# A change to a kernel

A Trainium2 kernel in raw Bass. Each change is traced through the code before it is run; then its result is given, and at the end why.

## The inputs

From the reference program:

~~~python
kernel_name = 'mk_gnn_ffn_d1_gnn_r32_e16d57'
~~~

The reference program's inputs, by name, type and shape:

~~~text
x: float32 [3125, 256]
src: int32 [53125]
dst: int32 [53125]
edge_attr_4: float32 [53125, 4]
L0_gnn_mlp_w: float32 [5, 512, 256]
L0_gnn_mlp_b: float32 [5, 256]
L0_gnn_ew1: float32 [5, 1, 128]
L0_gnn_ew2: float32 [5, 3, 128]
L0_gnn_bn_g: float32 [5, 256]
L0_gnn_bn_b: float32 [5, 256]
L0_ffn_Wg: float32 [256, 8]
L0_ffn_bg: float32 [8]
L0_ffn_bias: float32 [8]
L0_ffn_W1: float32 [8, 256, 512]
L0_ffn_b1: float32 [8, 512]
L0_ffn_W2: float32 [8, 512, 256]
L0_ffn_b2: float32 [8, 256]
~~~

## The kernel

This version passes the check below. Parts that the changes do not touch are left out, as marked.

~~~python
import concourse.bass as bass
from concourse import mybir
from contextlib import ExitStack
F32 = mybir.dt.float32
I32 = mybir.dt.int32
U32 = mybir.dt.uint32
I16 = mybir.dt.int16
U8 = mybir.dt.uint8
BF16 = mybir.dt.bfloat16
F16 = mybir.dt.float16
F8 = mybir.dt.float8e4
SIZE = {F32: 4, I32: 4, U32: 4, I16: 2, U8: 1, BF16: 2, F16: 2, F8: 1}
ALU = mybir.AluOpType
ACT = mybir.ActivationFunctionType
XYZ = mybir.AxisListType.X
N = 3125
D = 256
E = 53125
L = 5
P = 125
NT = N // P
H = D // 128
CH = 128
NCH = 416
NB = 4
CB = NCH // NB
U = 8
W = 50
NW = (N + W - 1) // W
LANES = NW + NT
PAIRS = (NW + 1) // 2
MAX_FIRST = NCH - U
MAX_TURNS = (NCH + U - 1) // U
NCHP = NCH + U
DST_PAD = 3500
FIELDS = 5
GROUPS = (NT + FIELDS - 1) // FIELDS
assert GROUPS * FIELDS == NT
GW = GROUPS * W
PW = 2 * W
# ... lines 41 to 47 stand in the diff
BIG = 1000.0
CQ = 500
COLS = [(q, min(CQ, N - q)) for q in range(0, N, CQ)]
NQ = len(COLS)
PARTS = 3
K4 = PARTS * PARTS * 4
# ... lines 54 to 56 left out
LB = 16
NLB = NCH // LB
SLOTS = 5
# ... lines 60 to 65 stand in the diff
TT = 128
J = (2 * N + NE * (TT - 1)) // TT
XB = 4
assert J % XB == 0
def gnn_ffn_program(nc, x, src, dst, edge_attr, mlp_w, mlp_b, ew1, ew2, bn_g, bn_b,
                    wg, bg, gbias, w1, b1, w2, b2, out):
    ctx = ExitStack()
    with ctx:
        base = (nc.sbuf_base + 31) // 32 * 32
        class Region:
            def __init__(self, start):
                self.at = start
            def __call__(self, name, shape, dt):
                n = SIZE[dt]
                for s in shape[1:]:
                    n *= s
                t = nc.alloc_sbuf_tensor_at(name, shape, dt, offset=base + self.at)
                self.at = (self.at + n + 31) // 32 * 32
                assert base + self.at <= nc.sbuf_usable_end, name
                return t
        def sem(name):
            return ctx.enter_context(nc.semaphore(name))
        bank = [ctx.enter_context(nc.psum_tensor(f"bank{i}", [128, 512], F32)) for i in range(8)]
        keep = Region(0)
        at = keep("at", [P, NT * N], F8)
        hT_at = keep.at
        hT = keep("hT", [128, H, N], F32)
        dinvB_at = keep.at
        dinvB = keep("dinvB", [128, N], F32)
        s4T = keep("s4T", [K4, N], BF16)
        keep.at = (dinvB_at + 2 * 4 * N + 31) // 32 * 32
        maskK = keep("maskK", [K4, PARTS], F32)
        ident = keep("ident", [128, 128], F32)
        ones = keep("ones", [128, 128], F32)
        dinvP = keep("dinvP", [P, NT], F32)
        dstE = keep("dstE", [128, NCHP], F32)
# ... lines 102 to 105 left out
        xstart = keep.at
        r = Region(xstart)
        aggT = r("aggT", [128, H, N], F32)
        w_at = r.at
        wcur = r("wcur", [128, 2 * H, D], F32)
        wraw = r("wraw", [128, 2 * H, D], F32)
# ... lines 112 to 118 stand in the diff
        prm = r("prm", [128, 3, H], F32)
        zst = r("zst", [128, H, NQ, 6], F32)
        zmv = r("zmv", [128, H, 2], F32)
        cf = r("cf", [128, 6, H], F32)
        cfi = r("cfi", [128, 2, H], I32)
# ... lines 124 to 136 stand in the diff
        negI = r("negI", [128, 128], BF16)
# ... lines 138 to 150 stand in the diff
        dsrc = r("dsrc", [128, NCH], F32)
        slrow = [r(f"slrow{i}", [128, LB * CH], I16) for i in range(2)]
        ohT = r("ohT", [P, 2, LB * CH], BF16)
        assert r.at <= w_at
        r = Region(encI_at)
# ... lines 156 to 167 stand in the diff
        eaC = r("eaC", [CB, NB, CH * 4], F32)
        dstC = r("dstC", [CB, NB, CH], F32)
# ... lines 170 to 173 left out
        tg = r("tg", [128, NCH], F32)
        powI = r("powI", [128, NCH], I32)
# ... lines 176 to 188 left out
        xmv = r("xmv", [P, NT, 2], F32)
        xve = r("xve", [P, NT], F32)
# ... lines 191 to 207 stand in the diff
        dtile = r("dtile", [128, NCH], I16)
        dplace = r("dplace", [128, NCH], I16)
        iotaL = r("iotaL", [128, P, 2], I16)
# ... lines 211 to 214 left out
        drem = r("drem", [P, 2, NT], F32)
        assert r.at <= m_at + NT * 2 * D * SIZE[F16]
# ... lines 217 to 230 stand in the diff
        b2B = r("b2B", [128, NE, D], F32)
        b1T = r("b1T", [128, NE, FK], F32)
        ohR_at = r.at
        ohR = r("ohR", [P, NT, TT], F32)
        after = r.at
# ... lines 236 to 285 left out
        after = r.at
# ... lines 287 to 297 left out
        iota8 = r("iota8", [P, NE], F32)
        iotaJ = r("iotaJ", [P, J], F32)
# ... lines 300 to 305 stand in the diff
        gix = r("gix", [128, U], I32)
        grow = r("grow", [128, U, 2, D], F16)
        gsel = r("gsel", [128, U, P + 1], BF16)
# ... lines 309 to 317 left out
        s_eaE = sem("s_eaE")
# ... lines 319 to 328 left out
        s_xn = sem("s_xn")
        s_xT = sem("s_xT")
        s_xTe = sem("s_xTe")
# ... lines 332 to 335 left out
        s_now = [sem(f"s_now{r}") for r in range(2)]
        s_oh = [sem(f"s_oh{r}") for r in range(2)]
        s_free = [sem(f"s_free{r}") for r in range(2)]
        s_cnt = sem("s_cnt")
        s_enc = sem("s_enc")
        s_nib = sem("s_nib")
        s_xf = sem("s_xf")
        s_at = sem("s_at")
# ... lines 344 to 346 left out
        s_ohT = sem("s_ohT")
        s_ohM = sem("s_ohM")
# ... lines 349 to 357 stand in the diff
        s_s4K = sem("s_s4K")
        s_s4T = sem("s_s4T")
        s_s4Te = sem("s_s4Te")
# ... lines 361 to 367 left out
        s_lo = sem("s_lo")
        s_agg = sem("s_agg")
        s_agge = sem("s_agge")
# ... lines 371 to 382 left out
        s_gr = [[sem(f"s_gr{l}_{j}") for j in range(U // 2)] for l in range(L)]
# ... lines 384 to 389 left out
        s_apart = sem("s_apart")
# ... lines 391 to 434 left out
        def tail_dmas(sp, tile, dram, width, s):
            full = (NB - 1) * CB * CH
            last = (CB - 1) * CH
            sp.dma_start(tile[:, 0:NB - 1, :], dram[0:full * width].rearrange("(b p e) -> p b e", b=NB - 1, p=CB)).then_inc(s, 16)
            sp.wait_ge(s_mem, 1)
# ... lines 440 to 446 stand in the diff
        def chunk_of(first, i):
            return nc.s_assert_within(first + U * i, 0, NCH - 1, skip_runtime_bounds_check_because="a window's turns start before its last chunk")
        def first_chunk(eng, w):
            return eng.value_load(rng[0:1, bass.ds(w, 1)], min_val=0, max_val=MAX_FIRST)
        def turns(eng, w):
            return eng.value_load(rng[0:1, bass.ds(LANES + w, 1)], min_val=1, max_val=MAX_TURNS)
        def turns_before(eng, w, least=0):
            return eng.value_load(rng[0:1, bass.ds(2 * LANES + w, 1)], min_val=least, max_val=NW * MAX_TURNS)
# ... lines 455 to 459 left out
        def nought(n):
            return zeros[:, 0:1].to_broadcast([128, n])
        def dense_after(w):
            done = 0
            for v in range(w + 1):
                ready = NT * H * max((v - 3) // (CQ // W), 0)
                done = min(done + DENSE_W, ready, DENSE)
            return done
        def gather_pool(pool):
            pool.wait_ge(s_flag, 1)
            with pool.If(pool.value_load(flag[0:1, 0:1], min_val=0, max_val=1) == 1):
                total = all_turns(pool)
                for l in range(L):
                    pool.wait_ge(s_lo, NT * (l + 1))
                    if l == 0:
                        pool.wait_ge(s_agg, H * NQ)
                    pool.dma_start(m_dram.rearrange("(t p) c -> p t c", p=P), m[:, :, :, :].rearrange("p t k c -> p t (k c)")).then_inc(s_md, 16)
                    pool.wait_ge(s_md, 16 * (l + 1))
                    with pool.Fori(0, NT) as t:
                        first, mine, before = tile_turns(pool, t)
# ... lines 480 to 491 left out
        def gather_dve(dve, l):
# ... lines 493 to 497 left out
            with dve.Fori(0, NT) as t:
                first, mine, before = tile_turns(dve, t)
# ... lines 500 to 513 left out
        def gather_pe(pe, l):
            total = all_turns(pe)
            with pe.Fori(0, NT) as t:
                first, mine, before = tile_turns(pe, t)
# ... lines 518 to 533 left out
        def load_layer(sp, l):
            row = lambda a: a[bass.ds(l, 1), :]
            sp.dma_start(wraw[:, :, :], mlp_w[bass.ds(l, 1), :, :].rearrange("a (k p) c -> p (a k) c", p=128)).then_inc(s_w, 16)
            with nc.allow_non_contiguous_dma(reason="a few values for each channel"):
                for n, a in enumerate((mlp_b, bn_g, bn_b)):
                    sp.dma_start(prm[:, n, :], row(a).rearrange("a (h p) -> p (a h)", p=128)).then_inc(s_w, 16)
                sp.dma_start(ewT[:, 0, 3:4], ew1[bass.ds(l, 1), :, :].rearrange("a j c -> c (a j)")).then_inc(s_w, 16)
                sp.dma_start(ewT[:, 1, 0:3], ew2[bass.ds(l, 1), :, :].rearrange("a j c -> c (a j)")).then_inc(s_w, 16)
        LOADS = 6
        def m_rows_dve(dve, base):
            for t in range(NT):
                dve.wait_ge(s_hi, base(NT) + t + 1)
                dve.scalar_tensor_tensor(m[:, t, 1, :], bank[t % 4][0:P, 0:D], dinvP[:, t:t + 1], m[:, t, 0, :],
                                         ALU.mult, ALU.subtract).then_inc(s_lo, 1)
        def m_rows_act(act, base, normalise=None):
            if normalise:
                normalise(0)
            for t in range(NT):
# ... lines 552 to 554 left out
                act.activation(m[:, t, 0, :], bank[t % 4][0:P, 0:D], ACT.Copy, scale=dinvP[:, t:t + 1]).then_inc(s_hi, 1)
        def row_pe(pe, base, prev, t):
            if prev and t % (CQ // P) == 0:
                pe.wait_ge(s_h, prev(NQ) + t // (CQ // P) + 1)
            if t >= 4:
                pe.wait_ge(s_lo, base(NT) + t - 3)
# ... lines 561 to 577 stand in the diff
                last = pe.matmul(bank[3][0:K4, 0:D], ewK[:, h, :], wraw[:, H + h, :], start=h == 0, stop=h == H - 1)
            last.then_inc(s_ewp, 1)
        EW_STEPS = 8
        def attributes_dve(dve, base):
            dve.wait_ge(s_ewp, base(1) + 1)
            n = [0]
            def step(ins):
                n[0] += 1
                ins.then_inc(s_ew, 1)
                dve.wait_ge(s_ew, base(EW_STEPS) + n[0])
# ... lines 588 to 597 left out
            dve.sem_inc(s_ewm, 1)
        def aggregate_pe(pe, base, prev, l):
            gathers = pe.value_load(flag[0:1, 0:1], min_val=0, max_val=1)
            with pe.If(gathers == 1):
                for t in range(NT):
                    row_pe(pe, base, prev, t)
                pe.wait_ge(s_lo, base(NT) + NT)
                pe.sem_inc(s_apart, 1)
# ... lines 606 to 659 left out
            def step(ins):
                count[0] += 1
                ins.then_inc(s_ls, 1)
                dve.wait_ge(s_ls, base(LAYER_STEPS) + count[0])
# ... lines 664 to 924 left out
        def experts_pe(pe):
# ... lines 926 to 988 left out
            def across(j, u):
                pe.wait_ge(s_h1c, j + 1)
                for k in range(FK):
                    last = pe.transpose(bank[4 + u][:, k * TT:(k + 1) * TT], h1[:, u, k * 128:(k + 1) * 128], ident[:, :])
                last.then_inc(s_hT, 1)
# ... lines 994 to 1059 left out
        def _(pool):
            done = [0]
            def step(ins):
                done[0] += 1
                ins.then_inc(s_po, 1)
                pool.wait_ge(s_po, done[0])
# ... lines 1066 to 1094 left out
        def _(dve):
            done = [0]
            def step(ins):
                done[0] += 1
                ins.then_inc(s_dv, 1)
                dve.wait_ge(s_dv, done[0])
# ... lines 1101 to 1116 left out
            dve.tensor_copy(cmmB[:, :, :], cmm[:, :, :].rearrange("p a b -> p (a b)").unsqueeze(2).to_broadcast([CB, 2 * NB, LANES])).then_inc(s_edges, 1)
# ... lines 1118 to 1120 left out
            dve.scalar_tensor_tensor(slC[:, :, :].rearrange("p b e -> p (b e)"), tb[0:CB, :], float(-P), sc, ALU.mult, ALU.add).then_inc(s_slC, 1)
            dve.wait_ge(s_tp, 8)
            srcE = ta[:, 0:NCH]
            step(dve.memset(srcX[:, NCH:NCHP], 0))
# ... lines 1125 to 1134 stand in the diff
            step(dve.tensor_copy(dtile[:, :], srcE))
            step(dve.scalar_tensor_tensor(dplace[:, :], srcE, float(-P), dstE[:, 0:NCH], ALU.mult, ALU.add))
# ... lines 1137 to 1151 stand in the diff
            rounded(rowK[:, 0:1], rowK[:, 0:1], rowK[:, 1:2])
            for a in range(PARTS):
                dve.tensor_scalar(maskK[:, a:a + 1], rowK[:, 0:1], float(a), None, ALU.is_equal)
            isT, first_dst, width = (lane[:, n:n + 1] for n in (1, 2, 3))
# ... lines 1156 to 1179 left out
            for lanes in (slice(0, NW, 2), slice(1, NW, 2), slice(NW, LANES)):
                mine = rngf[:, 1, lanes]
                step(dve.tensor_tensor_scan(rngf[:, 2, lanes], ones[0:1, 0:mine.shape[1]], mine, 0.0, ALU.mult, ALU.add))
            step(dve.tensor_copy(rng[:, 3 * LANES:3 * LANES + 1], rngf[:, 2, LANES - 1:LANES]))
            dve.tensor_tensor(rng[:, 2 * LANES:3 * LANES], rngf[:, 2, :], rngf[:, 1, :], ALU.subtract).then_inc(s_rng, 1)
            def by_pairs(a, width):
                n = a.shape[1] // 2
                return a.rearrange("p (c k) -> p c k", k=2).unsqueeze(2).to_broadcast([128, n, width, 2])
            def to_all(a, n):
                return a.unsqueeze(1).to_broadcast([128, n, a.shape[1], 2])
# ... lines 1190 to 1196 stand in the diff
                    for n in range(NT):
                        last = dve.bn_stats(xst[:, n, :], xin[:, n, :])
# ... lines 1199 to 1211 left out
                dve.tensor_tensor(ohL[:, b % 2, :, :, :], to_all(iotaL[:, :, :], HB // 2), by_pairs(dplace[:, c:c + HB], P), ALU.is_equal).then_inc(s_hist, 1)
            dve.wait_ge(s_eaE, 4)
            dve.wait_ge(s_sld, 16)
            dve.tensor_tensor(ohM[:, :, :, :], to_all(iotaT2[:, :, :], NCH // 2), by_pairs(s16[:, :], NT), ALU.not_equal).then_inc(s_ohM, 1)
# ... lines 1216 to 1218 left out
            dve.sem_inc(s_var, 1)
# ... lines 1220 to 1229 left out
            dve.sem_inc(s_dpart, 1)
            def sources(b):
# ... lines 1232 to 1234 left out
                dve.tensor_scalar(ohT[:, b % 2, :], slrow[b % SLOTS][0:P, :], iotaP[0:P, :], None, ALU.is_equal).then_inc(s_ohT, 1)
            def low_half(t):
                dve.wait_ge(s_hi, t + 1)
# ... lines 1238 to 1337 stand in the diff
            dve.tensor_scalar(flag[:, :], bank[0][0:1, 0:1], float(E), None, ALU.not_equal).then_inc(s_flag, 1)
            dve.wait_ge(s_flag, 1)
# ... lines 1340 to 1353 left out
        def _(act):
            for j in range(4):
                act.wait_ge(s_tp, 9 + j)
                act.activation(eaE[:, :, j], bank[2 + j][:, 0:NCH], ACT.Copy).then_inc(s_eaE, 1)
            act.wait_ge(s_var, 1)
            act.activation(xsd[:, :], xve[:, :], ACT.Sqrt).then_inc(s_std, 1)
            act.wait_ge(s_xf, 1)
            def normal(t):
# ... lines 1362 to 1410 stand in the diff
                m_rows_act(act, base, normalise_act(act, prev, False))
                linear_act(act, base)
# ... lines 1413 to 1420 left out
        def _(pe):
            pe.wait_ge(s_mem, 2)
            for n, tile in enumerate((dstC, srcC)):
                pe.wait_ge(s_edges, n + 1)
                for b in range(NB):
                    pe.transpose(bank[n][:, b * CB:(b + 1) * CB], tile[:, b, :], ident[0:CB, 0:CB]).then_inc(s_tp, 1)
# ... lines 1427 to 1436 left out
            for j in range(4):
                for b in range(NB):
                    last = pe.transpose(bank[2 + j][:, b * CB:(b + 1) * CB], eaC[:, b, j:j + 4 * (CH - 1) + 1:4], ident[0:CB, 0:CB])
# ... lines 1440 to 1450 stand in the diff
                for j in range(HB):
# ... lines 1452 to 1462 stand in the diff
            pe.wait_ge(s_ohM, 1)
            pe.wait_ge(s_negI, 1)
            for b in range(NLB):
                pe.wait_ge(s_ohT, b + 1)
                if b >= 2:
                    pe.wait_ge(s_ds, b - 1)
                out_b = bank[b % 2][:, 0:LB * NT]
                pe.matmul(out_b.rearrange("p (a c t) -> p a c t", c=2, t=NT), negI[:, :], ohM[:, b * LB // 2:(b + 1) * LB // 2, :, :].rearrange("p a t c -> p a c t"),
                          start=True, stop=False)
                for c in range(LB):
# ... lines 1473 to 1502 stand in the diff
                for unit in range(done, n):
# ... lines 1504 to 1540 stand in the diff
            pe.matmul(bank[0][0:1, 0:1], ones[0:P, 0:1], bad[:, :], start=True, stop=True).then_inc(s_flagp, 1)
            pe.wait_ge(s_flag, 1)
# ... lines 1543 to 1556 left out
def kernel(**inputs):
# ... lines 1558 to 1562 left out
    for name in INPUTS:
        a = np.ascontiguousarray(inputs[name])
        arrays["in_" + name] = a
        args.append(nc.dram_tensor("in_" + name, a.shape, mybir.dt.from_np(a.dtype), kind="ExternalInput").ap())
    out = nc.dram_tensor("out_rows", (N + TT, D), F32, kind="ExternalOutput").ap()
    gnn_ffn_program(nc, *args, out)
    done = run_bass_kernel_spmd(nc, [arrays], core_ids=[0])
    return done.results[0]["out_rows"][:N]
~~~

## The check

Each version is built for the chip and then run in the instruction-level simulator with its race detector on. The run must end, and the outputs must be finite and agree with the reference within bounds. A version can fail by a data race, a semaphore race, a deadlock, NaN or inf, wrong values, a read of memory that it has not written, or a refusal by the build. The simulator fills memory that was never written with NaN and refuses most reads of bytes that still belong to an earlier tile.

## Change 1, to the kernel above

~~~diff
--- before.py
+++ after.py
@@ -41,7 +41,6 @@
 HB = 26
 NHB = NCH // HB
 X_AT = 4
-ACROSS_AT = 7
 NIBBLES = 0x0F0F0F
 KEY = 3584
 MAGIC = 12582912.0
@@ -60,6 +59,11 @@
 SLAB = NCH // 2
 DENSE = H * NQ * NT
 DENSE_W = 6
+SB = CQ // W
+BT = CQ // P
+ROWS = 14
+LATE = 8
+LATE_COLS = LATE // H * CQ
 NE = 8
 F = 512
 FK = F // 128
@@ -112,7 +116,7 @@
         ewm = r("ewm", [K4, D], BF16)
         ewp = r("ewp", [K4, PARTS, D], BF16)
         ewr = r("ewr", [K4, 2, D], F32)
-        r.at = max(r.at, (w_at + NCHP * 12 * SIZE[BF16] + 31) // 32 * 32)
+        r.at = max(r.at, (w_at + NCHP * ROWS * SIZE[BF16] + 31) // 32 * 32)
         w_end = r.at
         ewT = r("ewT", [128, H, 4], F32)
         ewK = r("ewK", [128, H, K4], F32)
@@ -124,13 +128,9 @@
         inv = r("inv", [128, H], F32)
         m_at = r.at
         m = r("m", [P, NT, 2, D], F16)
-        dst3 = r("dst3", [128, NCHP], I16)
-        key16 = r("key16", [128, NCHP], I16)
-        slpow = r("slpow", [128, 2, NCHP], BF16)
-        nowK = r("nowK", [128, 2, U], I16)
-        nowT = r("nowT", [128, 2, 2, U], BF16)
-        nowD = r("nowD", [128, 2, U], I16)
-        nowW = r("nowW", [128, 2, U, 12], BF16)
+        kd = r("kd", [128, 2, NCHP], I16)
+        nowKD = r("nowKD", [128, 2, 2, U], I16)
+        now = r("now", [128, 2, ROWS, U], BF16)
         iotaP = r("iotaP", [128, 1], F32)
         zeros = r("zeros", [128, 128], BF16)
         rng = r("rng", [1, 3 * LANES + 1], I32)
@@ -138,13 +138,16 @@
         iotaD0 = r("iotaD0", [128, P + 1], I16)
         iotaD = r("iotaD", [128, P + 1], I16)
         iotaS = r("iotaS", [128, 128, 2], BF16)
+        iotaD2 = r("iotaD2", [128, W, 2], I16)
         sums = r("sums", [P, PAIRS * FIELDS], F32)
         bad = r("bad", [P, 1], F32)
-        encB = r("encB", [P, 2, GROUPS * PW], I32)
+        encB = r("encB", [P, GROUPS * PW], I32)
+        s4r = r("s4r", [12, CQ], F32)
+        ohD_1 = r("ohD_1", [128, U // 2, W, 2], BF16)
         r = Region((dinvB_at + 4 * N + 31) // 32 * 32 + (2 * N + 31) // 32 * 32)
         encI_at = r.at
         encI = r("encI", [P, 2, GROUPS * PW], I32)
-        iotaK = r("iotaK", [128, GW, 2], I16)
+        ohS_1 = r("ohS_1", [128, U // 2, 128, 2], BF16)
         assert r.at <= dinvB_at + 2 * 4 * N
         r = Region(xstart)
         eaE = r("eaE", [128, NCH, 4], F32)
@@ -156,12 +159,19 @@
         rem = r("rem", [128, SLAB, 4], F32)
         assert r.at <= dinvB_at + 2 * 4 * N
         r = Region(w_at)
-        w12 = r("w12", [128, NCHP, 12], BF16)
+        tab = r("tab", [128, ROWS, NCHP], BF16)
+        s4h = r("s4h", [P, BT, PARTS, PARTS, 4], BF16)
         assert r.at <= w_end
-        r = Region(w_at)
-        cnt1 = r("cnt1", [128, 2, U // 2, GW, 2], BF16)
-        ohS = r("ohS", [128, 2, U // 2, 128, 2], BF16)
-        assert r.at <= w_end
+        cnt1 = []
+        for side in range(2):
+            r = Region((xstart + 4 * (side * N + LATE_COLS) + 31) // 32 * 32)
+            cnt1.append(r(f"cnt1_{side}", [128, U // 2, GW, 2], BF16))
+            assert r.at <= xstart + 4 * (side + 1) * N + 12
+        r = Region((NT * 6 * CQ + 31) // 32 * 32)
+        ohS_0 = r("ohS_0", [128, U // 2, 128, 2], BF16)
+        ohD_0 = r("ohD_0", [128, U // 2, W, 2], BF16)
+        assert r.at <= NT * N
+        ohS, ohD = (ohS_0, ohS_1), (ohD_0, ohD_1)
         r = Region(0)
         dstI = r("dstI", [CB, NB, CH], I32)
         srcI = r("srcI", [CB, NB, CH], I32)
@@ -191,17 +201,14 @@
         xsd = r("xsd", [P, NT], F32)
         xt1 = r("xt1", [P, NT], F32)
         xin = r("xin", [P, NT, D], F32)
-        s4r_at = r.at
-        s4r = r("s4r", [12, NW * W], F32)
+        xin_end = r.at
         s16 = r("s16", [128, NCH], I16)
         iotaT2 = r("iotaT2", [128, NT, 2], I16)
         xrs = r("xrs", [P, NT], F32)
         xsh = r("xsh", [P, NT], F32)
         dinvT = r("dinvT", [NT, P], F32)
         dpart = r("dpart", [P, 3, NT], BF16)
-        iotaD2 = r("iotaD2", [128, W, 2], I16)
-        ohD = r("ohD", [128, 2, U // 2, W, 2], BF16)
-        assert r.at <= hT_at
+        assert r.at <= NT * 6 * CQ
         r = Region(m_at)
         ohL = r("ohL", [128, 2, HB // 2, P, 2], BF16)
         ohG = r("ohG", [128, 2, HB // 2, NT, 2], BF16)
@@ -217,14 +224,7 @@
         r = Region(0)
         ohM = r("ohM", [128, NCH // 2, NT, 2], BF16)
         slrow += [r(f"slrow{i}", [128, LB * CH], I16) for i in range(2, SLOTS)]
-        assert r.at <= s4r_at - 4 * NT * D
-        s4K_at = NT * 4 * CQ + 16
-        r = Region(s4K_at)
-        s4K = r("s4K", [P, NT, K4], F32)
-        s4s = r("s4s", [P, NT, 4], F32)
-        s4P = r("s4P", [P, NT, 4], F32)
-        s4h = r("s4h", [P, 2, NT, 4], BF16)
-        assert r.at <= s4r_at
+        assert r.at <= xin_end - 4 * NT * D
         r = Region(0)
         x2 = r("x2", [P, NT, D], F32)
         xn = r("xn", [P, NT, D], F32)
@@ -300,6 +300,8 @@
         iotaT = r("iotaT", [P, TT], F32)
         iotaN = r("iotaN", [P, NT], F32)
         iotaX = r("iotaX", [128, 1], F32)
+        iotaK = r("iotaK", [128, GW, 2], I16)
+        s4P = r("s4P", [P, BT, 4], F32)
         assert r.at <= xstart
         xn_dram = nc.dram_tensor("xn_dram", (N, D), F32, kind="Internal").ap()
         r = Region(0)
@@ -349,9 +351,6 @@
         s_negI = sem("s_negI")
         s_lk = sem("s_lk")
         s_ds = sem("s_ds")
-        s_nowD = [sem(f"s_nowD{r}") for r in range(2)]
-        s_ohD = [sem(f"s_ohD{r}") for r in range(2)]
-        s_freeD = [sem(f"s_freeD{r}") for r in range(2)]
         s_s4 = sem("s_s4")
         s_s4r = sem("s_s4r")
         s_s4t = sem("s_s4t")
@@ -440,7 +439,14 @@
             sp.dma_start(tile[0:CB - 1, NB - 1, :], dram[full * width:(full + last) * width].rearrange("(p e) -> p e", p=CB - 1)).then_inc(s, 16)
             rest = E - full - last
             sp.dma_start(tile[CB - 1:CB, NB - 1, 0:rest * width], dram[(full + last) * width:E * width].rearrange("(p e) -> p e", p=1)).then_inc(s, 16)
-        S4_BANKS = (2, 3)
+        TURN = bank[4]
+        FIRST = (5, 6, 7)
+        def sums_of(b):
+            return bank[2 + b % 2][0:12, 0:min(CQ, NW * W - CQ * b)]
+        def tiles_of(b):
+            return range(BT * b, min(BT * (b + 1), NT))
+        def last_of(b):
+            return min(SB * (b + 1), NW) - 1
         def at_block(q):
             a, w = COLS[q]
             return at[:, NT * a:NT * (a + w)].rearrange("p (s c) -> p s c", c=w)
@@ -561,17 +567,18 @@
             for h in range(H):
                 last = pe.transpose(bank[t % 4][0:P, h * 128:(h + 1) * 128], hT[:, h, t * P:(t + 1) * P], ident[:, :])
             last.then_inc(s_tr, 1)
-        def dense(pe, g, s):
+        LATER = (4, 5, 6, 7)
+        def dense(pe, g, s, banks=LATER):
             (a, w), h = COLS[g // H], g % H
             for k in range(2):
-                last = pe.matmul(bank[4 + g % 4][:, 0:w], m[:, s, k, h * 128:(h + 1) * 128], at_block(g // H)[:, s, :],
+                last = pe.matmul(bank[banks[g % len(banks)]][:, 0:w], m[:, s, k, h * 128:(h + 1) * 128], at_block(g // H)[:, s, :],
                                  start=s == 0 and k == 0, stop=s == NT - 1 and k == 1)
             if s == NT - 1:
                 last.then_inc(s_agg, 1)
-        def evict(dve, base, g):
+        def evict(dve, base, g, banks=LATER):
             (a, w), h = COLS[g // H], g % H
             dve.wait_ge(s_agg, base(H * NQ) + g + 1)
-            dve.tensor_tensor(aggT[:, h, a:a + w], bank[4 + g % 4][:, 0:w], dinvB[:, a:a + w], ALU.mult).then_inc(s_agge, 1)
+            dve.tensor_tensor(aggT[:, h, a:a + w], bank[banks[g % len(banks)]][:, 0:w], dinvB[:, a:a + w], ALU.mult).then_inc(s_agge, 1)
         def attributes_pe(pe, base):
             pe.wait_ge(s_wc, base(1) + 1)
             for h in range(H):
@@ -1125,10 +1132,9 @@
             step(dve.tensor_copy(srcX[:, 0:NCH], bank[1][:, 0:NCH]))
             tileE = tb[:, 0:NCH]
             step(dve.memset(dstE[:, NCH:NCHP], float(DST_PAD)))
-            step(dve.memset(key16[:, NCH:NCHP], DST_PAD))
-            step(dve.memset(slpow[:, :, NCH:NCHP], 0.0))
-            step(dve.memset(dst3[:, NCH:NCHP], DST_PAD))
-            step(dve.tensor_copy(dst3[:, 0:NCH], bank[0][:, 0:NCH]))
+            step(dve.memset(kd[:, :, NCH:NCHP], DST_PAD))
+            step(dve.memset(tab[:, :, NCH:NCHP], 0.0))
+            step(dve.tensor_copy(kd[:, 1, 0:NCH], bank[0][:, 0:NCH]))
             step(dve.tensor_copy(dstE[:, 0:NCH], bank[0][:, 0:NCH]))
             step(dve.tensor_scalar(tg[:, :], dstE[:, 0:NCH], float(-(P // 2)), 1.0 / P, ALU.add, ALU.mult))
             rounded(srcE, tg[:, :], tg[:, :])
@@ -1137,15 +1143,15 @@
             step(dve.tensor_copy(srcE, bank[1][:, 0:NCH]))
             step(dve.tensor_scalar(tg[:, :], srcE, float(-(P // 2)), 1.0 / P, ALU.add, ALU.mult))
             rounded(tileE, tg[:, :], tg[:, :])
-            step(dve.scalar_tensor_tensor(slpow[:, 0, 0:NCH], tileE, float(-P), srcE, ALU.mult, ALU.add))
+            step(dve.scalar_tensor_tensor(tab[:, 12, 0:NCH], tileE, float(-P), srcE, ALU.mult, ALU.add))
             step(dve.tensor_copy(s16[:, :], tileE))
             step(dve.tensor_scalar(srcE, tileE, -(FIELDS - 1) / 2, 1.0 / FIELDS, ALU.add, ALU.mult))
             rounded(tg[:, :], srcE, srcE)
-            step(dve.scalar_tensor_tensor(key16[:, 0:NCH], tg[:, :], float(KEY), dstE[:, 0:NCH], ALU.mult, ALU.add))
+            step(dve.scalar_tensor_tensor(kd[:, 0, 0:NCH], tg[:, :], float(KEY), dstE[:, 0:NCH], ALU.mult, ALU.add))
             step(dve.scalar_tensor_tensor(srcE, tg[:, :], float(-FIELDS), tileE, ALU.mult, ALU.add))
             step(dve.tensor_scalar(srcE, srcE, 4.0, 127.0, ALU.mult, ALU.add))
             step(dve.tensor_scalar(powI[:, :], srcE, float(2 ** 23), None, ALU.mult))
-            step(dve.tensor_copy(slpow[:, 1, 0:NCH], powI[:, :].bitcast(F32)))
+            step(dve.tensor_copy(tab[:, 13, 0:NCH], powI[:, :].bitcast(F32)))
             dve.tensor_scalar(negI[:, :], ident[:, :], -4.0, None, ALU.mult).then_inc(s_negI, 1)
             dve.wait_ge(s_mem, 3)
             step(dve.tensor_scalar(rowK[:, 0:1], iotaP[0:K4, :], -(K4 // PARTS - 1) / 2, PARTS / K4, ALU.add, ALU.mult))
@@ -1190,7 +1196,6 @@
             dve.wait_ge(s_rng, 1)
             for side in range(2):
                 dve.sem_inc(s_free[side], 1)
-                dve.sem_inc(s_freeD[side], 1)
             for b in range(NHB):
                 if b == X_AT:
                     dve.wait_ge(s_x, 32)
@@ -1238,100 +1243,94 @@
                 dve.scalar_tensor_tensor(m[:, t, 1, :], xin[:, t, :], dinvP[:, t:t + 1], m[:, t, 0, :], ALU.mult, ALU.subtract).then_inc(s_lo, 1)
             def parts(k, lo):
                 chunks = slice(lo, lo + SLAB)
+                value = lambda n: tab[:, n:n + 4, chunks].rearrange("p j c -> p c j")
                 if k == 0:
                     step(dve.tensor_tensor(eaE[:, chunks, :], eaE[:, chunks, :], dsrc[:, chunks].unsqueeze(2).to_broadcast([128, SLAB, 4]), ALU.mult))
                 if k == 1:
-                    step(dve.tensor_copy(w12[:, chunks, 0:4], eaE[:, chunks, :]))
+                    step(dve.tensor_copy(value(0), eaE[:, chunks, :]))
                 if k == 2:
-                    step(dve.tensor_tensor(rem[:, :, :], eaE[:, chunks, :], w12[:, chunks, 0:4], ALU.subtract))
+                    step(dve.tensor_tensor(rem[:, :, :], eaE[:, chunks, :], value(0), ALU.subtract))
                 if k == 3:
-                    step(dve.tensor_copy(w12[:, chunks, 4:8], rem[:, :, :]))
+                    step(dve.tensor_copy(value(4), rem[:, :, :]))
                 if k == 4:
-                    step(dve.tensor_tensor(eaE[:, chunks, :], rem[:, :, :], w12[:, chunks, 4:8], ALU.subtract))
+                    step(dve.tensor_tensor(eaE[:, chunks, :], rem[:, :, :], value(4), ALU.subtract))
                 if k == 5:
-                    step(dve.tensor_copy(w12[:, chunks, 8:12], eaE[:, chunks, :]))
-            step(dve.memset(w12[:, NCH:NCHP, :], 0.0))
+                    step(dve.tensor_copy(value(8), eaE[:, chunks, :]))
             sources(0)
             for b in range(NLB):
                 if b + 1 < NLB:
                     sources(b + 1)
+                if b:
+                    low_half(b - 1)
                 dve.wait_ge(s_lk, b + 1)
                 dve.tensor_reduce(dsrc[:, b * LB:(b + 1) * LB], bank[b % 2][:, 0:LB * NT].rearrange("p (c s) -> p c s", s=NT), axis=XYZ, op=ALU.max).then_inc(s_ds, 1)
                 if b == SLAB // LB:
                     dve.wait_ge(s_ds, SLAB // LB)
                 parts(b - SLAB // LB, 0)
+            assert NLB > NT
             dve.wait_ge(s_ds, NLB)
             for k in range(6):
                 parts(k, SLAB)
             dve.memset(ewT[:, :, :], 0.0)
             dve.memset(inv[:, :], 2.0 ** -H0_EXP).then_inc(s_ez, 1)
             dve.wait_ge(s_ez, 1)
+            zero = lambda n: 0
+            def low_nibbles(u):
+                dve.wait_ge(s_enc, u + 1)
+                if u:
+                    dve.wait_ge(s_at, u)
+                dve.tensor_scalar(encB[:, :], encI[:, u % 2, :], NIBBLES, None, ALU.bitwise_and).then_inc(s_nib, 1)
+            def high_nibbles(u):
+                dve.wait_ge(s_nib, 2 * u + 1)
+                dve.tensor_scalar(encI[:, u % 2, :], encI[:, u % 2, :], 4, NIBBLES, ALU.logical_shift_right, ALU.bitwise_and).then_inc(s_nib, 1)
+            def attribute_sums(b):
+                tiles = tiles_of(b)
+                n = len(tiles)
+                x, parts = s4P[:, 0:n, :], s4h[:, 0:n, :, :, :]
+                def thrice(v):
+                    return v.unsqueeze(2).to_broadcast([P, n, PARTS, 4])
+                dve.wait_ge(s_s4t, b + 1)
+                step(dve.tensor_reduce(x, TURN[0:P, 0:12 * n].rearrange("p (t k j) -> p t j k", t=n, k=3), axis=XYZ, op=ALU.add))
+                step(dve.tensor_tensor(x, x, dinvP[:, tiles[0]:tiles[0] + n].unsqueeze(2).to_broadcast([P, n, 4]), ALU.mult))
+                for k in range(2):
+                    step(dve.tensor_copy(parts[:, :, :, k, :], thrice(x)))
+                    step(dve.tensor_tensor(x, x, parts[:, :, 0, k, :], ALU.subtract))
+                dve.tensor_copy(parts[:, :, :, 2, :], thrice(x)).then_inc(s_s4K, 1)
+            evicted = 0
             ahead = first_chunk(dve, 0), turns(dve, 0), turns_before(dve, 0)
             for w in range(NW):
                 side = w % 2
-                first, mine, before = ahead
+                first, mine, past = ahead
                 with dve.Fori(0, mine) as i:
                     c = chunk_of(first, i)
-                    dve.wait_ge(s_freeD[side], before + i + 1)
-                    dve.tensor_scalar(nowD[:, side, :], dst3[:, bass.ds(c, U)], float(-W * w), None, ALU.add)
-                    dve.tensor_copy(nowW[:, side, :, :], w12[:, bass.ds(c, U), :]).then_inc(s_nowD[side], 1)
-                    dve.wait_ge(s_nowD[side], before + i + 1)
-                    dve.tensor_tensor(ohD[:, side, :, :, :], to_all(iotaD2[:, :, :], U // 2),
-                                      by_pairs(nowD[:, side, :], W), ALU.is_equal).then_inc(s_ohD[side], 1)
-                ahead = first_chunk(dve, (w + 1) % NW), turns(dve, (w + 1) % NW), turns_before(dve, (w + 1) % NW)
-                if w % 2 == 0 and w // 2 < NT:
-                    low_half(w // 2)
-            zero = lambda n: 0
-            def nibbles(u):
-                dve.wait_ge(s_enc, u + 1)
-                if u:
-                    dve.wait_ge(s_at, u)
-                dve.tensor_scalar(encB[:, 0, :], encI[:, u % 2, :], NIBBLES, None, ALU.bitwise_and)
-                dve.tensor_scalar(encB[:, 1, :], encI[:, u % 2, :], 4, NIBBLES, ALU.logical_shift_right, ALU.bitwise_and).then_inc(s_nib, 1)
-            def attribute_sums():
-                dve.wait_ge(s_s4t, 1)
-                step(dve.tensor_reduce(s4s[:, :, :], bank[7][0:P, 0:12 * NT].rearrange("p (t k j) -> p t j k", t=NT, k=3), axis=XYZ, op=ALU.add))
-                step(dve.tensor_tensor(s4P[:, :, :], s4s[:, :, :], dinvP[:, :].unsqueeze(2).to_broadcast([P, NT, 4]), ALU.mult))
-                part = [s4K[:, :, :].rearrange("p t (a b j) -> p t a b j", a=PARTS, j=4)[:, :, :, b, :] for b in range(PARTS)]
-                def thrice(v):
-                    return v.unsqueeze(2).to_broadcast([P, NT, PARTS, 4])
-                step(dve.tensor_copy(s4h[:, 0, :, :], s4P[:, :, :]))
-                step(dve.tensor_copy(part[0], thrice(s4h[:, 0, :, :])))
-                step(dve.tensor_tensor(s4s[:, :, :], s4P[:, :, :], s4h[:, 0, :, :], ALU.subtract))
-                step(dve.tensor_copy(s4h[:, 1, :, :], s4s[:, :, :]))
-                step(dve.tensor_copy(part[1], thrice(s4h[:, 1, :, :])))
-                step(dve.tensor_tensor(s4P[:, :, :], s4s[:, :, :], s4h[:, 1, :, :], ALU.subtract))
-                dve.tensor_copy(part[2], thrice(s4P[:, :, :])).then_inc(s_s4K, 1)
-            dve.wait_ge(s_s4, NQ)
-            evicted = 0
-            for w in range(NW):
-                side = w % 2
-                first, mine, before = ahead
-                with dve.Fori(0, mine) as i:
-                    c = chunk_of(first, i)
-                    dve.wait_ge(s_free[side], before + i + 1)
-                    dve.tensor_copy(nowT[:, side, :, :], slpow[:, :, bass.ds(c, U)])
-                    dve.tensor_scalar(nowK[:, side, :], key16[:, bass.ds(c, U)], float(-W * w), None, ALU.add).then_inc(s_now[side], 1)
-                    dve.wait_ge(s_now[side], (before + i) * 2 + 1)
-                    dve.tensor_tensor(ohS[:, side, :, :, :], to_all(iotaS[:, :, :], U // 2), by_pairs(nowT[:, side, 0, :], 128), ALU.is_equal).then_inc(s_now[side], 1)
-                    dve.tensor_tensor(cnt1[:, side, :, :, :], to_all(iotaK[:, :, :], U // 2), by_pairs(nowK[:, side, :], GW), ALU.is_equal)
-                    dve.wait_ge(s_now[side], (before + i) * 2 + 2)
-                    dve.tensor_tensor(ohS[:, side, :, :, :], ohS[:, side, :, :, :], by_pairs(nowT[:, side, 1, :], 128), ALU.mult).then_inc(s_oh[side], 1)
+                    dve.wait_ge(s_free[side], past + i + 1)
+                    dve.tensor_copy(now[:, side, :, :], tab[:, :, bass.ds(c, U)])
+                    dve.tensor_scalar(nowKD[:, side, :, :], kd[:, :, bass.ds(c, U)], float(-W * w), None, ALU.add).then_inc(s_now[side], 1)
+                    dve.wait_ge(s_now[side], (past + i) * 2 + 1)
+                    dve.tensor_tensor(ohS[side][:, :, :, :], to_all(iotaS[:, :, :], U // 2), by_pairs(now[:, side, 12, :], 128), ALU.is_equal).then_inc(s_now[side], 1)
+                    dve.tensor_tensor(ohD[side][:, :, :, :], to_all(iotaD2[:, :, :], U // 2), by_pairs(nowKD[:, side, 1, :], W), ALU.is_equal)
+                    dve.tensor_tensor(cnt1[side][:, :, :, :], to_all(iotaK[:, :, :], U // 2), by_pairs(nowKD[:, side, 0, :], GW), ALU.is_equal)
+                    dve.wait_ge(s_now[side], (past + i) * 2 + 2)
+                    dve.tensor_tensor(ohS[side][:, :, :, :], ohS[side][:, :, :, :], by_pairs(now[:, side, 13, :], 128), ALU.mult).then_inc(s_oh[side], 1)
                 if w + 1 < NW:
                     ahead = first_chunk(dve, w + 1), turns(dve, w + 1), turns_before(dve, w + 1)
-                if w == 1:
-                    attribute_sums()
-                if side and w > 1:
-                    nibbles(w // 2 - 1)
+                if w > 1:
+                    (high_nibbles if side else low_nibbles)(w // 2 - 1)
+                if w > SB and w % SB == 3:
+                    attribute_sums(w // SB - 1)
                 if w == 5:
                     dve.wait_ge(s_dBd, 32)
-                while NT * (evicted + 1) <= dense_after(w - 1):
-                    evict(dve, zero, evicted)
+                while evicted < LATE and NT * (evicted + 1) <= dense_after(w - 1):
+                    evict(dve, zero, evicted, FIRST)
                     evicted += 1
-            for u in range((NW - 2) // 2, PAIRS):
-                nibbles(u)
+            assert NW % 2
+            high_nibbles(PAIRS - 2)
+            low_nibbles(PAIRS - 1)
+            high_nibbles(PAIRS - 1)
+            attribute_sums(NQ - 2)
+            attribute_sums(NQ - 1)
             for g in range(evicted, H * NQ):
-                evict(dve, zero, g)
+                evict(dve, zero, g, FIRST)
             dve.wait_ge(s_at, PAIRS)
             dve.tensor_reduce(bad[:, :], sums[:, :], axis=XYZ, op=ALU.add).then_inc(s_flagp, 1)
             dve.wait_ge(s_flagp, 2)
@@ -1362,49 +1361,53 @@
                 act.activation(xin[:, t, :], xin[:, t, :], ACT.Identity, scale=xrs[:, t:t + 1], bias=xsh[:, t:t + 1]).then_inc(s_xn, 1)
             def turned(t):
                 act.wait_ge(s_xT, t + 1)
-                act.activation(hT[:, :, t * P:(t + 1) * P], bank[4 + t % 2][:, 0:H * P].rearrange("p (h n) -> p h n", h=H), ACT.Copy).then_inc(s_xTe, 1)
-            early = (NHB - ACROSS_AT) * 2
+                act.activation(hT[:, :, t * P:(t + 1) * P], bank[4 + t % 4][:, 0:H * P].rearrange("p (h n) -> p h n", h=H), ACT.Copy).then_inc(s_xTe, 1)
             for t in range(NT):
                 normal(t)
-                if 1 <= t <= early:
-                    turned(t - 1)
             act.wait_ge(s_var, 2)
             act.activation(dsd[:, :], deg1[:, :], ACT.Sqrt).then_inc(s_std, 1)
             act.wait_ge(s_dpart, 1)
             act.wait_ge(s_xn, NT)
             for t in range(NT):
                 act.activation(m[:, t, 0, :], xin[:, t, :], ACT.Copy, scale=dinvP[:, t:t + 1]).then_inc(s_hi, 1)
-                if early + t < NT:
-                    turned(early + t)
-            for q, (a, w) in enumerate(COLS):
-                act.wait_ge(s_s4, q + 1)
-                width = min(CQ, NW * W - a)
-                act.activation(s4r[:, a:a + width], bank[S4_BANKS[q % 2]][0:12, 0:width], ACT.Copy).then_inc(s_s4r, 1)
+            def sums_out(b):
+                act.wait_ge(s_s4, b + 1)
+                if b:
+                    act.wait_ge(s_s4t, b)
+                act.activation(s4r[:, 0:sums_of(b).shape[1]], sums_of(b), ACT.Copy).then_inc(s_s4r, 1)
+            def rows_out(b):
+                a, w = COLS[b]
+                act.wait_ge(s_s4T, b + 1)
+                act.activation(s4T[:, a:a + w], TURN[0:K4, 0:w], ACT.Copy, scale=-0.25).then_inc(s_s4Te, 1)
             for u in range(PAIRS + 1):
                 if u < PAIRS:
                     act.wait_ge(s_cnt, u + 1)
                     if u >= 2:
-                        act.wait_ge(s_nib, u - 1)
+                        act.wait_ge(s_at, u - 1)
                     act.activation(encI[:, u % 2, :], bank[u % 2][0:P, 0:GROUPS * PW], ACT.Copy).then_inc(s_enc, 1)
                 if u:
                     v = u - 1
-                    act.wait_ge(s_nib, v + 1)
                     a = PW * v
                     q, n = a // CQ, min(PW, N - a)
                     a -= CQ * q
                     for odd in range(2):
-                        byte = encB[:, odd, :].bitcast(U8).rearrange("p (g n k) -> p k g n", g=GROUPS, k=4)
+                        act.wait_ge(s_nib, 2 * v + 1 + odd)
+                        byte = (encI[:, v % 2, :] if odd else encB[:, :]).bitcast(U8).rearrange("p (g n k) -> p k g n", g=GROUPS, k=4)
                         for f in range((FIELDS + 1 - odd) // 2):
                             field = odd + 2 * f
                             last = act.activation(at_block(q)[:, field:field + FIELDS * (GROUPS - 1) + 1:FIELDS, a:a + n],
                                                   byte[:, f, :, 0:n], ACT.Copy, saturate=False,
                                                   accum_out=sums[:, FIELDS * v + field:FIELDS * v + field + 1])
                     last.then_inc(s_at, 1)
-                if 4 <= u < 4 + NQ:
-                    q = u - 4
-                    a, w = COLS[q]
-                    act.wait_ge(s_s4T, q + 1)
-                    act.activation(s4T[:, a:a + w], bank[S4_BANKS[q % 2]][0:K4, 0:w], ACT.Copy).then_inc(s_s4Te, 1)
+                for b in range(NQ):
+                    if last_of(b) // 2 == u:
+                        sums_out(b)
+                for t in range(4 * u, min(4 * u + 4, NT)):
+                    turned(t)
+                if 2 * u + 1 > SB and (2 * u + 1) % SB == 5:
+                    rows_out((2 * u + 1) // SB - 1)
+            for b in range(NQ - 2, NQ):
+                rows_out(b)
             linear_act(act, lambda n: 0)
             with act.Fori(0, L - 2) as i:
                 prev, base = (lambda n: act.snap(i * n)), (lambda n: act.snap(i * n + n))
@@ -1440,11 +1443,10 @@
                 last.then_inc(s_tp, 1)
             pe.wait_ge(s_rng, 1)
             def across(t):
-                pe.wait_ge(s_xn, t + 1)
-                if t >= 2:
-                    pe.wait_ge(s_xTe, t - 1)
+                if t >= 4:
+                    pe.wait_ge(s_xTe, t - 3)
                 for h in range(H):
-                    last = pe.transpose(bank[4 + t % 2][:, h * P:(h + 1) * P], xin[:, t, h * 128:(h + 1) * 128], ident[0:P, 0:P])
+                    last = pe.transpose(bank[4 + t % 4][:, h * P:(h + 1) * P], xin[:, t, h * 128:(h + 1) * 128], ident[0:P, 0:P])
                 last.then_inc(s_xT, 1)
             for b in range(NHB):
                 pe.wait_ge(s_hist, b + 1)
@@ -1452,11 +1454,6 @@
                     last = pe.matmul(bank[6][0:NT, 0:P], ohG[:, b % 2, j // 2, :, j % 2], ohL[:, b % 2, j // 2, :, j % 2],
                                      start=b == 0 and j == 0, stop=b == NHB - 1 and j == HB - 1)
                 last.then_inc(s_histf if b < NHB - 1 else s_deg, 1)
-                if b == ACROSS_AT:
-                    pe.wait_ge(s_eaE, 4)
-                if b >= ACROSS_AT:
-                    for t in range(2 * (b - ACROSS_AT), 2 * (b - ACROSS_AT) + 2):
-                        across(t)
             pe.wait_ge(s_dT, 1)
             pe.transpose(bank[7][0:P, 0:NT], dinvT[:, :], ident[0:NT, 0:NT]).then_inc(s_dT, 1)
             pe.wait_ge(s_dpart, 1)
@@ -1473,30 +1470,20 @@
                     for k in range(3):
                         last = pe.matmul(out_b[:, c * NT:(c + 1) * NT], ohT[:, b % 2, c * CH:(c + 1) * CH], dpart[:, k, :], start=False, stop=c == LB - 1 and k == 2)
                 last.then_inc(s_lk, 1)
-                if b + 2 * (NHB - ACROSS_AT) < NT:
-                    across(b + 2 * (NHB - ACROSS_AT))
-            for w in range(NW):
-                side, q = w % 2, W * w // CQ
-                out_w = bank[S4_BANKS[q % 2]][0:12, W * w - CQ * q:W * (w + 1) - CQ * q]
-                mine, before = turns(pe, w), turns_before(pe, w)
-                if W * w == CQ * q:
-                    if q >= 2:
-                        pe.wait_ge(s_s4r, q - 1)
-                    pe.matmul(bank[S4_BANKS[q % 2]][0:12, 0:CQ], zeros[:, 0:12], nought(CQ), start=True, stop=False)
-                with pe.Fori(0, mine) as i:
-                    pe.wait_ge(s_ohD[side], before + i + 1)
-                    pe.sem_inc(s_apart, 1)
-                    for j in range(U):
-                        last = pe.matmul(out_w, nowW[:, side, j, :], ohD[:, side, j // 2, :, j % 2], start=False, stop=False)
-                    last.then_inc(s_freeD[side], 1)
-                if w == NW - 1 or W * (w + 1) == CQ * (q + 1):
-                    pe.matmul(bank[S4_BANKS[q % 2]][0:12, 0:CQ], zeros[:, 0:12], nought(CQ), start=False, stop=True).then_inc(s_s4, 1)
-            pe.wait_ge(s_s4r, NQ)
-            for t in range(NT):
-                last = pe.transpose(bank[7][0:P, 12 * t:12 * (t + 1)], s4r[:, t * P:(t + 1) * P], ident[0:12, 0:12])
-            last.then_inc(s_s4t, 1)
+            pe.wait_ge(s_ds, NLB)
+            pe.wait_ge(s_xn, NT)
+            def turn_sums(b):
+                pe.wait_ge(s_s4r, b + 1)
+                pe.wait_ge(s_s4Te, b) if b else pe.wait_ge(s_xTe, NT)
+                for n, t in enumerate(tiles_of(b)):
+                    last = pe.transpose(TURN[0:P, 12 * n:12 * (n + 1)], s4r[:, n * P:(n + 1) * P], ident[0:12, 0:12])
+                last.then_inc(s_s4t, 1)
+            def turn_rows(b):
+                pe.wait_ge(s_s4K, b + 1)
+                for n, t in enumerate(tiles_of(b)):
+                    last = pe.matmul(TURN[0:K4, n * P:(n + 1) * P], s4h[:, n, :, :, :].rearrange("p a b j -> p (a b j)"), negI[0:P, 0:P], start=True, stop=True)
+                last.then_inc(s_s4T, 1)
             pe.sem_inc(s_tr, NT)
-            pe.wait_ge(s_lo, NT)
             zero = lambda n: 0
             done = 0
             def dense_to(n):
@@ -1504,37 +1491,53 @@
                     g, t = unit // NT, unit % NT
                     if t == 0:
                         pe.wait_ge(s_at, min(CQ // PW * (g // H + 1), PAIRS))
-                        if g >= 4:
-                            pe.wait_ge(s_agge, g - 3)
-                    dense(pe, g, t)
+                        if g >= len(FIRST):
+                            pe.wait_ge(s_agge, g - len(FIRST) + 1)
+                    dense(pe, g, t, FIRST)
                 return n
+            ahead = turns(pe, 0), turns_before(pe, 0)
             for w in range(NW):
-                side, u = w % 2, w // 2
+                side, u, b = w % 2, w // 2, w // SB
                 out_w = bank[u % 2][:, 0:GROUPS * PW].rearrange("p (g n) -> p g n", g=GROUPS)[:, :, W * side:W * (side + 1)]
-                mine, before = turns(pe, w), turns_before(pe, w)
+                sums_w = sums_of(b)[:, W * (w % SB):W * (w % SB + 1)]
+                mine, past = ahead
                 if not side:
                     if u >= 2:
                         pe.wait_ge(s_enc, u - 1)
                     pe.matmul(bank[u % 2][:, 0:GROUPS * PW], zeros[:, 0:128], nought(GROUPS * PW), start=True, stop=False)
+                if w % SB == 0:
+                    if b >= 2:
+                        pe.wait_ge(s_s4r, b - 1)
+                    pe.matmul(sums_of(b), zeros[:, 0:12], nought(sums_of(b).shape[1]), start=True, stop=False)
                 with pe.Fori(0, mine) as i:
-                    pe.wait_ge(s_oh[side], before + i + 1)
+                    pe.wait_ge(s_oh[side], past + i + 1)
                     pe.sem_inc(s_apart, 1)
                     for j in range(U):
-                        last = pe.matmul(out_w, ohS[:, side, j // 2, :, j % 2], cnt1[:, side, j // 2, :, j % 2].rearrange("p (g n) -> p g n", g=GROUPS),
+                        pe.matmul(sums_w, now[:, side, 0:12, j], ohD[side][:, j // 2, :, j % 2], start=False, stop=False)
+                    for j in range(U):
+                        last = pe.matmul(out_w, ohS[side][:, j // 2, :, j % 2], cnt1[side][:, j // 2, :, j % 2].rearrange("p (g n) -> p g n", g=GROUPS),
                                          start=False, stop=False)
                     last.then_inc(s_free[side], 1)
                 if side or w == NW - 1:
                     pe.matmul(bank[u % 2][:, 0:GROUPS * PW], zeros[:, 0:128], nought(GROUPS * PW), start=False, stop=True).then_inc(s_cnt, 1)
-                if w >= 5 and (w - 5) % 2 == 0 and (w - 5) // 2 < NQ:
-                    q = (w - 5) // 2
-                    a, n = COLS[q]
-                    pe.wait_ge(s_s4K, 1)
-                    if q >= 2:
-                        pe.wait_ge(s_s4Te, q - 1)
-                    for t in range(a // P, (a + n) // P):
-                        last = pe.transpose(bank[S4_BANKS[q % 2]][0:K4, t * P - a:(t + 1) * P - a], s4K[:, t, :], ident[0:P, 0:P])
-                    last.then_inc(s_s4T, 1)
+                if w == last_of(b):
+                    pe.matmul(sums_of(b), zeros[:, 0:12], nought(sums_of(b).shape[1]), start=False, stop=True).then_inc(s_s4, 1)
+                if w + 1 < NW:
+                    ahead = turns(pe, w + 1), turns_before(pe, w + 1)
+                for t in range(2 * w, min(2 * w + 2, NT)):
+                    across(t)
+                if w > SB and w % SB == 2:
+                    turn_sums(w // SB - 1)
+                if w > SB and w % SB == 5:
+                    turn_rows(w // SB - 1)
+                if w == SB + 2:
+                    pe.wait_ge(s_lo, NT)
                 done = dense_to(dense_after(w))
+            turn_rows(NQ - 2)
+            done = dense_to(min(done + NT, DENSE))
+            turn_sums(NQ - 1)
+            done = dense_to(min(done + NT, DENSE))
+            turn_rows(NQ - 1)
             dense_to(DENSE)
             pe.wait_ge(s_s4Te, NQ)
             pe.wait_ge(s_flagp, 1)
~~~

### Trace

Step 1. Hunks in order.
- Constants: ACROSS_AT goes; SB = 500//50 = 10, BT = 500//125 = 4, ROWS, LATE = 8, LATE_COLS = 8//2*500 = 2000 arrive.
- Memory: w12, slpow, key16, dst3 become tab and kd; nowK/nowT/nowD/nowW become nowKD and now; encB loses its second half; s4r becomes one block wide; cnt1, ohS and ohD become per-side tiles in new places; s4K and s4s go; s4h, s4P and iotaK move.
- Semaphores s_nowD, s_ohD, s_freeD go.
- Helpers: TURN = bank[4], FIRST = (5,6,7), sums_of in banks 2 and 3, tiles_of, last_of; dense and evict take a bank list.
- DVE: tables written under the new names, low_half moved into the lookup loop, two window loops fused into one, nibbles split in two, attribute_sums per block.
- ACT: turned moves into the pair loop with banks 4 to 7; sums_out and rows_out are placed in that loop.
- PE: across moves into the window loop; turn_sums and turn_rows use TURN, and dense in dense_to uses FIRST.

Step 2. Space. NCHP = 424. tab is 14*424*2 = 11872 bytes and s4h 5*36*2 = 360, ending at 12232 past w_at. wcur and wraw alone are 4096 each, and `r.at = max(r.at, ...)` covers only the 11872, so the assert needs the later tiles in the weight region: those include ewm 512, ewp 1536, ewr 2048, which take 8192 to 12288. It holds.
In the second dinvB half, from dinvB_at: 12512 + 6272 = 18784, encI 4000 gives 22784, ohS_1 2048 gives 24832, under 25000 (alignment of dinvB_at is by Region). ohS_0 and ohD_0: 75008 + 2048 + 800 = 77856, under 78125. cnt1 is 4000 bytes each: 8000 to 12000 and 20512 to 24512, inside their asserts.
The m region tail shrinks: about 7904 bytes out, about 7264 in.

Step 3. Do the new placements overlap live data? cnt1 lies in aggT columns from 2000 up. In the loop `while evicted < LATE` keeps g below 8, so block below 4 and column below 2000; that guard closes it. ohS_0 lies in at's block 6 (bytes 75000 up). Block 6 is first written for v = 30, at u = 31, after `act.wait_ge(s_cnt, u + 1)` with 32, which the PE gives only after window 62. The last ohS reads are before that.

Step 4. The fused turn. DVE waits s_free, writes now and nowKD, increments s_now, waits, builds ohS, ohD and cnt1, then the multiply increments s_oh. The PE waits `s_oh[side], past + i + 1`, reads now, ohD, ohS and cnt1, and the last matmul increments s_free. With two sides the initial sem_inc on s_free opens the first turn. The s_oh multiply follows the ohD and cnt1 writes on the same queue, and DVE is strict FIFO. The counts agree.

Step 5. Nibbles. low_nibbles(u) runs at w = 2u+2 and needs s_enc u+1, hence s_cnt u+1, given at w = 2u+1. high_nibbles(u) waits 2u+1 and rewrites encI in place; ACT refills that half only after `act.wait_ge(s_at, u - 1)`. encB is rewritten after s_at u. Trips u = 0, 1 and 31 order properly.

Step 6. Transposes of x against ACT. The PE does across(2w), across(2w+1) after window w; ACT does turned(4u) to turned(4u+3) at pair u, after `act.wait_ge(s_cnt, u + 1)`.
w = 0, 1: t = 0..3 with no wait. u = 0: s_cnt 1 comes at w = 1; turned 0..3 follow.
w = 2: across(4), across(5) need s_xTe 1 and 2, given at u = 0.
w = 4: across(8) needs 5, given at u = 1, which needs s_cnt 2 from w = 3.
w = 11: across(22), across(23) need s_xTe 19 and 20, given at u = 4 (16..19), which needs s_cnt 5 from w = 9.
w = 12: across(24) needs s_xTe 21, from u = 5, which needs s_cnt 6 from w = 11. The buffer waits all move.

Step 7. What follows across(24) in the same PE trip? At w = 12, `if w > SB and w % SB == 2` is true, so turn_sums(0) runs. It waits `s_s4r` 1: sums_out(0) is at u = last_of(0)//2 = 9//2 = 4, reached. Then `pe.wait_ge(s_s4Te, b) if b else pe.wait_ge(s_xTe, NT)`: b = 0, so s_xTe must reach 25.
Which trip gives the 25th? `range(4 * u, min(4 * u + 4, NT))` gives 20..23 at u = 5 and only 24 at u = 6. So turned(24) belongs to u = 6.
Trip u = 6 begins with `act.wait_ge(s_cnt, u + 1)`, s_cnt 7, since 6 is below PAIRS = 32. s_cnt is incremented under `if side or w == NW - 1`: w = 1 gives 1, w = 11 gives 6, w = 13 gives 7. Window 13 lies after turn_sums(0) in the PE's queue.

Step 8. Can anything break the ring? PE waits at w = 12 for s_xTe 25, held at 24; ACT waits at u = 6 for s_cnt 7, held at 6. Printed increments of s_xTe are in turned only, and of s_cnt in that one line. Each engine's stream blocks at its wait, so a later instruction cannot pass. DVE can run window 13's first turn, then stops in attribute_sums(0) on s_s4t 1, and cannot help. The earlier PE waits in steps 6 and 5 do not stop first, so the ring is reached.

Step 9. The remaining places. Dense starts at w = 13, as (13-3)//10 = 1, using bank 5; banks 5 to 7 last hold t = 21..23, guarded by the same s_xTe wait. The order is good, but that point is never reached. turn_rows(0) at w = 15 waits s_s4K, which attribute_sums(0) gives at w = 13; rows_out(0) is at u = 7, where 15 % 10 == 5. These later counts agree among themselves. s4h @ negI by -4 with scale -0.25 restores the value.

Step 10. Weighing. The stop in steps 7 and 8 depends on no timing: PE at window 12 and ACT at pair 6 wait on each other on every schedule. Operands, space and earlier orderings show no earlier fault; who fills iotaK and guards the load of wraw stands in left-out lines. The forecast is a deadlock.

Verdict before the run: it deadlocks (chance of passing: 4 in 100).

### Result

The version deadlocked.

~~~text
DeadlockException: Deadlock detected!
simulate(): machine quiescent with 20 timeline(s) still parked — deadlock:
  core 0 I-12851: parked on SemWait { wait: SyncWait { sync_type: semaphore, id: 119, ant_name: Some("s_xTe"), wait_mode: sem_ge_imm, wait_value: Some(25), wait_reg: None }, receive_overhead_ns: 29 }
  core 0 I-293: parked on SemWait { wait: SyncWait { sync_type: semaphore, id: 130, ant_name: Some("s_cnt"), wait_mode: sem_ge_imm, wait_value: Some(32), wait_reg: None }, receive_overhead_ns: 0 }
  core 0 I-4108: parked on SemWait { wait: SyncWait { sync_type: semaphore, id: 149, ant_name: Some("s_s4t"), wait_mode: sem_ge_imm, wait_value: Some(1), wait_reg: None }, receive_overhead_ns: 7 }
[cut]
~~~

## Trying a fix

Steps 7 and 8 found this ring. I-12851 is the PE's s_xTe 25 in turn_sums(0); I-4108 is the DVE's s_s4t 1 in attribute_sums(0). I-293 wants s_cnt 32, so it is another waiter, likely in a left-out line; ACT's s_cnt 7 is presumably cut.

~~~diff
--- before.py
+++ after.py
@@ -1403,5 +1403,5 @@
                     if last_of(b) // 2 == u:
                         sums_out(b)
-                for t in range(4 * u, min(4 * u + 4, NT)):
+                for t in range(NT if u > SB // 2 else 4 * u, NT if u >= SB // 2 else 4 * u + 4):
                     turned(t)
                 if 2 * u + 1 > SB and (2 * u + 1) % SB == 5:
~~~

Pair 5 now runs turned(20) to turned(24), once each. Before waiting for across(24), ACT has given s_enc 6 and s_at 5, so window 12 can finish; turned(20) gives the s_xTe 21 that across(24) needs. turn_sums(0) then proceeds, and turn_sums(5) stays at window 62. Recounts of the later block, nibble and dense waits find no ring. The main risk is a hidden fault around iotaK and s4P, whose region starts in left-out lines. Chance of passing: 77 in 100.

The patched version failed with a data race.

~~~text
RaceCondition: Single-core race (core 0)
WRITE(s4T_52) without proper synchronization with prior op WRITE(s4T_52) which is Activation instruction #286, but this WRITE is only synchronized with Activation instructions through #279.
Prior Instruction I-9762 : ACT Activation wait:S[s_s4T]>=6 out=[dt.bfloat16@s4T_52_set+2500:[[3125, 36], [1, 500]]] in=[dt.float32@bank4_set:[[512, 36], [1, 500]], 0, -0.25, 0] func=ActivationFunctionType.Copy  update:S[s_s4Te]++1
Current Instruction I-9764 : ACT Activation wait:S[s_s4T]>=6 out=[dt.bfloat16@s4T_52_set+2500:[[3125, 36], [1, 500]]] in=[dt.float32@bank4_set:[[512, 36], [1, 500]], 0, -0.25, 0] func=ActivationFunctionType.Copy  update:S[s_s4Te]++1
~~~

### A second try, on top of the first

The first fault is gone: the run passes window 12, and a fault that the deadlock hid now shows. I-9762 and I-9764 are the same ACT copy: out at s4T+2500, 500 wide, after s_s4T 6. That is rows_out(5), called twice. The pair loop calls it where (2 * u + 1) % SB == 5, so at u = 7, 12, 17, 22, 27 and 32, giving b = 0 to 5; u = 32 exists because the range is PAIRS + 1. The added tail, range(NQ - 2, NQ), then gives 5 and 6. Nothing orders the second write of block 5 after the first, and s_s4Te would end at 8, not NQ = 7. Each block needs one call, so the tail should give block 6 alone. The other loops and tails give each block, tile or pair once.

~~~diff
--- before.py
+++ after.py
@@ -1407,5 +1407,5 @@
                 if 2 * u + 1 > SB and (2 * u + 1) % SB == 5:
                     rows_out((2 * u + 1) // SB - 1)
-            for b in range(NQ - 2, NQ):
+            for b in range(NQ - 1, NQ):
                 rows_out(b)
             linear_act(act, lambda n: 0)
~~~

Block 5 is written once, at u = 32, where turn_rows(5) needs only s_s4K 6, which asks nothing later of ACT. s_s4Te 6 then lets turn_sums(6) run, and rows_out(6) brings the count to 7, as the final PE wait expects. Dense group 11 needs s_agge 9, given after attribute_sums(6), so no ring forms. What remains is a fault in the later layers or in left-out lines. Chance of passing: 82 in 100.

The patched version passed the check.

The run confirms both patches together. The first alone failed, the second alone was not run, and the patched version was not run on a chip. They cure the ring and the double call. Pair 5 now also waits for `across(24)` in window 12, but it already gave s_enc 6 and s_at 5, and pair 6 needs window 13 anyway, so the moved and fused loops stay as the change has them. Bounding the pair loop's `rows_out` condition with `u < PAIRS` and keeping the old tail would also mend the repeat.

## Why change 1 failed

The rule comes from the code: a wait needs an increment that is not queued behind it in the ring of waits. Before the change every `turned` stood ahead of ACT's pair loop, so none depended on s_cnt.

The second fault has its own rule: where nothing orders or counts a repeat, a loop and its tail must share out the blocks, each once. The repeated call here writes the same bytes again with no wait for the first write, since its wait for s_s4T 6 is already met, and it counts twice on s_s4Te. Before the change `4 <= u < 4 + NQ` gave each block once, with no tail.

A chip would hang on the ring too, since an unsatisfiable set of semaphore waits hangs, as the debugging page of the Trainium skill says (not run).

The trace in hindsight. Steps 7 and 8 decided the deadlock, and they hold.

Step 9 is false in "These later counts agree among themselves": it did not try the extra trip u = 32 against the tail. The run reported the two writes of s4T. The repeated call also reads TURN a second time, and `turn_sums(6)` may start at s_s4Te 6, before that read; this is a likely second race, which no run reported. The patched version has neither.

Step 2 miscounts s4h. BT is 4, so s4h takes 4*36*2 = 288 bytes and ends at 12160 past w_at, not 360 and 12232; the assert against 12288 holds either way.

Step 10 left the iotaK filling and the wraw load to lines that are not printed; the last run passed with both as they stand.

To carry over. When per-tile work is spread over the trips of two engines' loops, find the trip that makes the last increment of each full-count wait and check that its own entry wait does not lie behind that wait. Also try loop conditions on the extra last trip, and compare the result with what the tail after the loop issues.
